# Degree scales computed in column chunks behind their own semaphore, and the stage orders of the "in" and "conv" phases rearranged on the Tensor, Scalar and Vector engines

A Trainium2 kernel in raw Bass, reviewed for correctness before it was run.

## The reference

~~~python
import numpy as np
import jax
import jax.numpy as jnp
def _softmax(x, axis=-1):
    return jax.nn.softmax(x, axis=axis)
def _gelu(x):
    return jax.nn.gelu(x, approximate=True)
def _silu(x):
    return jax.nn.silu(x)
def _sigmoid(x):
    return jax.nn.sigmoid(x)
def _layernorm(x, axis=-1, eps=1e-05):
    m = jnp.mean(x, axis=axis, keepdims=True)
    v = jnp.var(x, axis=axis, keepdims=True)
    return (x - m) / jnp.sqrt(v + eps)
def _scatter_add(tgt, idx, src, axis=0):
    return tgt.at[idx].add(src)
def _segment_sum(src, seg, n):
    return jax.ops.segment_sum(src, seg, n)
kernel_name = 'mk_gnn_preln_d4_gnn_r32_72e28a'
def setup_inputs(seed: int=0):
    np.random.seed(seed)
    _w = jnp.asarray
    def _rec_inputs():
        import jax
        import jax.numpy as jnp
        _gk = jax.random.key(seed)
        x = -0.0008691 + 1 * jax.random.normal(jax.random.fold_in(_gk, 1), (50000, 128), jnp.float32)
        src = jax.random.randint(jax.random.fold_in(_gk, 2), (50000,), 0, 50000, jnp.int32)
        dst = jax.random.randint(jax.random.fold_in(_gk, 3), (50000,), 0, 50000, jnp.int32)
        _o = jnp.argsort(dst, stable=True)
        src = src[_o]
        dst = dst[_o]
        return (x, src, dst)
    x, src, dst = _rec_inputs()
    def _L0_gnn_setup():
        import jax, jax.numpy as jnp
        import numpy as np
        N_NODES = 10000
        N_EDGES = 20000
        D = 128
        key = jax.random.key(seed)
        ks = jax.random.split(key, 8)
        x = jax.random.normal(ks[0], (N_NODES, D), dtype=jnp.float32)
        edge_index = jax.random.randint(ks[1], (2, N_EDGES), 0, N_NODES, dtype=jnp.int64)
        scale = 1.0 / np.sqrt(D)
        W0 = jax.random.normal(ks[2], (D, D), dtype=jnp.float32) * scale
        b0 = jax.random.normal(ks[3], (D,), dtype=jnp.float32) * scale
        W1 = jax.random.normal(ks[4], (D, D), dtype=jnp.float32) * scale
        b1 = jax.random.normal(ks[5], (D,), dtype=jnp.float32) * scale
        W2 = jax.random.normal(ks[6], (D, D), dtype=jnp.float32) * scale
        b2 = jax.random.normal(ks[7], (D,), dtype=jnp.float32) * scale
        return {'x': x, 'edge_index': edge_index, 'W0': W0, 'b0': b0, 'W1': W1, 'b1': b1, 'W2': W2, 'b2': b2}
    _L0_gnn_all = _L0_gnn_setup()
    _L0_gnn_in = {k: v for k, v in _L0_gnn_all.items() if k in ('W0', 'b0', 'W1', 'b1', 'W2', 'b2')}
    del _L0_gnn_all
    def _L1_gnn_setup():
        import jax, jax.numpy as jnp
        import numpy as np
        N_NODES = 3125
        N_EDGES = 20000
        D_FEAT = 128
        key = jax.random.key(seed)
        k1, k2, k3, k4 = jax.random.split(key, 4)
        x = jax.random.normal(k1, (N_NODES, D_FEAT), dtype=jnp.float32)
        edge_index = jax.random.randint(k2, (2, N_EDGES), 0, N_NODES, dtype=jnp.int64)
        W = jax.random.normal(k3, (D_FEAT, D_FEAT), dtype=jnp.float32) / np.sqrt(D_FEAT)
        W_self = jax.random.normal(k4, (D_FEAT, D_FEAT), dtype=jnp.float32) / np.sqrt(D_FEAT)
        return {'x': x, 'edge_index': edge_index, 'W': W, 'W_self': W_self}
    _L1_gnn_all = _L1_gnn_setup()
    _L1_gnn_in = {k: v for k, v in _L1_gnn_all.items() if k in ('W', 'W_self')}
    del _L1_gnn_all
    def _L2_gnn_setup():
        import jax, jax.numpy as jnp
        import numpy as np
        import math
        DIM = 128
        HEADS = 8
        HC = DIM // HEADS
        N = 50000
        E = 25000
        LEAKY_SLOPE = 0.2
        def _seg_softmax(logits, seg, n):
            m = jax.ops.segment_max(logits, seg, num_segments=n)
            m = jnp.where(jnp.isfinite(m), m, 0.0)
            e = jnp.exp(logits - m[seg])
            s = jax.ops.segment_sum(e, seg, num_segments=n)
            return e / jnp.maximum(s[seg], 1e-16)
        key = jax.random.key(seed)
        ks = jax.random.split(key, 20)
        sc = 1.0 / math.sqrt(DIM)
        inp = {'x': jax.random.normal(ks[0], (N, DIM), jnp.float32), 'edge_index': jax.random.randint(ks[1], (2, E), 0, N, jnp.int64), 'gat_w': jax.random.normal(ks[2], (DIM, DIM), jnp.float32) * sc, 'gat_att_src': jax.random.normal(ks[3], (HEADS, HC), jnp.float32) * sc, 'gat_att_dst': jax.random.normal(ks[4], (HEADS, HC), jnp.float32) * sc, 'gat_b': jnp.zeros((DIM,), jnp.float32), 'sage_wl': jax.random.normal(ks[5], (DIM, DIM), jnp.float32) * sc, 'sage_bl': jnp.zeros((DIM,), jnp.float32), 'sage_wr': jax.random.normal(ks[6], (DIM, DIM), jnp.float32) * sc, 'tr_wq': jax.random.normal(ks[7], (DIM, DIM), jnp.float32) * sc, 'tr_bq': jnp.zeros((DIM,), jnp.float32), 'tr_wk': jax.random.normal(ks[8], (DIM, DIM), jnp.float32) * sc, 'tr_bk': jnp.zeros((DIM,), jnp.float32), 'tr_wv': jax.random.normal(ks[9], (DIM, DIM), jnp.float32) * sc, 'tr_bv': jnp.zeros((DIM,), jnp.float32), 'tr_wskip': jax.random.normal(ks[10], (DIM, DIM), jnp.float32) * sc, 'tr_bskip': jnp.zeros((DIM,), jnp.float32), 'fus_w': jax.random.normal(ks[11], (3 * DIM, DIM), jnp.float32) * (1.0 / math.sqrt(3 * DIM)), 'fus_b': jnp.zeros((DIM,), jnp.float32), 'ln_g': jnp.ones((DIM,), jnp.float32), 'ln_b': jnp.zeros((DIM,), jnp.float32)}
        return inp
    _L2_gnn_all = _L2_gnn_setup()
    _L2_gnn_in = {k: v for k, v in _L2_gnn_all.items() if k in ('gat_w', 'gat_att_src', 'gat_att_dst', 'gat_b', 'sage_wl', 'sage_bl', 'sage_wr', 'tr_wq', 'tr_bq', 'tr_wk', 'tr_bk', 'tr_wv', 'tr_bv', 'tr_wskip', 'tr_bskip', 'fus_w', 'fus_b', 'ln_g', 'ln_b')}
    del _L2_gnn_all
    def _L3_gnn_setup():
        import jax, jax.numpy as jnp
        import numpy as np
        N = 3125
        E = 50000
        D_IN = 128
        D_H = 128
        D_OUT = 128
        key = jax.random.key(seed)
        ks = jax.random.split(key, 11)
        x = jax.random.normal(ks[0], (N, D_IN), dtype=jnp.float32)
        edge_index = jax.random.randint(ks[1], (2, E), 0, N, dtype=jnp.int32)
        s_in = 1.0 / np.sqrt(D_IN)
        s_h = 1.0 / np.sqrt(D_H)
        return {'x': x, 'edge_index': edge_index, 'W_neigh1': jax.random.uniform(ks[2], (D_H, D_IN), jnp.float32, -s_in, s_in), 'b_neigh1': jax.random.uniform(ks[3], (D_H,), jnp.float32, -s_in, s_in), 'W_self1': jax.random.uniform(ks[4], (D_H, D_IN), jnp.float32, -s_in, s_in), 'b_self1': jax.random.uniform(ks[5], (D_H,), jnp.float32, -s_in, s_in), 'W_neigh2': jax.random.uniform(ks[6], (D_OUT, D_H), jnp.float32, -s_h, s_h), 'b_neigh2': jax.random.uniform(ks[7], (D_OUT,), jnp.float32, -s_h, s_h), 'W_self2': jax.random.uniform(ks[8], (D_OUT, D_H), jnp.float32, -s_h, s_h), 'b_self2': jax.random.uniform(ks[9], (D_OUT,), jnp.float32, -s_h, s_h)}
    _L3_gnn_all = _L3_gnn_setup()
    _L3_gnn_in = {k: v for k, v in _L3_gnn_all.items() if k in ('W_neigh1', 'b_neigh1', 'W_self1', 'b_self1', 'W_neigh2', 'b_neigh2', 'W_self2', 'b_self2')}
    del _L3_gnn_all
    return {'x': x, 'src': src, 'dst': dst, 'L0_gnn_W0': _L0_gnn_in['W0'], 'L0_gnn_b0': _L0_gnn_in['b0'], 'L0_gnn_W1': _L0_gnn_in['W1'], 'L0_gnn_b1': _L0_gnn_in['b1'], 'L0_gnn_W2': _L0_gnn_in['W2'], 'L0_gnn_b2': _L0_gnn_in['b2'], 'L1_gnn_W': _L1_gnn_in['W'], 'L1_gnn_W_self': _L1_gnn_in['W_self'], 'L2_gnn_gat_w': _L2_gnn_in['gat_w'], 'L2_gnn_gat_att_src': _L2_gnn_in['gat_att_src'], 'L2_gnn_gat_att_dst': _L2_gnn_in['gat_att_dst'], 'L2_gnn_gat_b': _L2_gnn_in['gat_b'], 'L2_gnn_sage_wl': _L2_gnn_in['sage_wl'], 'L2_gnn_sage_bl': _L2_gnn_in['sage_bl'], 'L2_gnn_sage_wr': _L2_gnn_in['sage_wr'], 'L2_gnn_tr_wq': _L2_gnn_in['tr_wq'], 'L2_gnn_tr_bq': _L2_gnn_in['tr_bq'], 'L2_gnn_tr_wk': _L2_gnn_in['tr_wk'], 'L2_gnn_tr_bk': _L2_gnn_in['tr_bk'], 'L2_gnn_tr_wv': _L2_gnn_in['tr_wv'], 'L2_gnn_tr_bv': _L2_gnn_in['tr_bv'], 'L2_gnn_tr_wskip': _L2_gnn_in['tr_wskip'], 'L2_gnn_tr_bskip': _L2_gnn_in['tr_bskip'], 'L2_gnn_fus_w': _L2_gnn_in['fus_w'], 'L2_gnn_fus_b': _L2_gnn_in['fus_b'], 'L2_gnn_ln_g': _L2_gnn_in['ln_g'], 'L2_gnn_ln_b': _L2_gnn_in['ln_b'], 'L3_gnn_W_neigh1': _L3_gnn_in['W_neigh1'], 'L3_gnn_b_neigh1': _L3_gnn_in['b_neigh1'], 'L3_gnn_W_self1': _L3_gnn_in['W_self1'], 'L3_gnn_b_self1': _L3_gnn_in['b_self1'], 'L3_gnn_W_neigh2': _L3_gnn_in['W_neigh2'], 'L3_gnn_b_neigh2': _L3_gnn_in['b_neigh2'], 'L3_gnn_W_self2': _L3_gnn_in['W_self2'], 'L3_gnn_b_self2': _L3_gnn_in['b_self2']}
def reference(x, src, dst, L0_gnn_W0, L0_gnn_b0, L0_gnn_W1, L0_gnn_b1, L0_gnn_W2, L0_gnn_b2, L1_gnn_W, L1_gnn_W_self, L2_gnn_gat_w, L2_gnn_gat_att_src, L2_gnn_gat_att_dst, L2_gnn_gat_b, L2_gnn_sage_wl, L2_gnn_sage_bl, L2_gnn_sage_wr, L2_gnn_tr_wq, L2_gnn_tr_bq, L2_gnn_tr_wk, L2_gnn_tr_bk, L2_gnn_tr_wv, L2_gnn_tr_bv, L2_gnn_tr_wskip, L2_gnn_tr_bskip, L2_gnn_fus_w, L2_gnn_fus_b, L2_gnn_ln_g, L2_gnn_ln_b, L3_gnn_W_neigh1, L3_gnn_b_neigh1, L3_gnn_W_self1, L3_gnn_b_self1, L3_gnn_W_neigh2, L3_gnn_b_neigh2, L3_gnn_W_self2, L3_gnn_b_self2):
    import jax
    import jax.numpy as jnp
    def _L0_gnn_ref(x, edge_index, W0, b0, W1, b1, W2, b2):
        import jax, jax.numpy as jnp
        import numpy as np
        N_NODES = 10000
        N_EDGES = 20000
        D = 128
        n = x.shape[0]
        sl = jnp.arange(n, dtype=edge_index.dtype)
        ei = jnp.concatenate([edge_index, jnp.stack([sl, sl])], axis=1)
        row, col = (ei[0], ei[1])
        deg = jax.ops.segment_sum(jnp.ones(row.shape[0], x.dtype), col, num_segments=n)
        dinv = jnp.where(deg > 0, deg ** (-0.5), 0.0)
        norm = (dinv[row] * dinv[col])[:, None]
        for W, b in ((W0, b0), (W1, b1), (W2, b2)):
            h = jax.nn.relu(x @ W + b)
            msg = norm * h[row]
            x = jax.ops.segment_sum(msg, col, num_segments=n)
        return x
    def _L1_gnn_ref(x, edge_index, W, W_self):
        import jax, jax.numpy as jnp
        import numpy as np
        N_NODES = 3125
        N_EDGES = 20000
        D_FEAT = 128
        src = edge_index[0]
        tgt = edge_index[1]
        messages = jnp.take(x, src, axis=0) @ W
        aggr_out = jax.ops.segment_sum(messages, tgt, num_segments=x.shape[0])
        return aggr_out + x @ W_self
    def _L2_gnn_ref(x, edge_index, gat_w, gat_att_src, gat_att_dst, gat_b, sage_wl, sage_bl, sage_wr, tr_wq, tr_bq, tr_wk, tr_bk, tr_wv, tr_bv, tr_wskip, tr_bskip, fus_w, fus_b, ln_g, ln_b):
        import jax, jax.numpy as jnp
        import numpy as np
        import math
        DIM = 128
        HEADS = 8
        HC = DIM // HEADS
        N = 50000
        E = 25000
        LEAKY_SLOPE = 0.2
        def _seg_softmax(logits, seg, n):
            m = jax.ops.segment_max(logits, seg, num_segments=n)
            m = jnp.where(jnp.isfinite(m), m, 0.0)
            e = jnp.exp(logits - m[seg])
            s = jax.ops.segment_sum(e, seg, num_segments=n)
            return e / jnp.maximum(s[seg], 1e-16)
        n = x.shape[0]
        src, dst = (edge_index[0], edge_index[1])
        loop = jnp.arange(n, dtype=src.dtype)
        s2 = jnp.concatenate([src, loop])
        d2 = jnp.concatenate([dst, loop])
        h = (x @ gat_w).reshape(n, HEADS, HC)
        a_src = (h * gat_att_src).sum(-1)
        a_dst = (h * gat_att_dst).sum(-1)
        logits = jax.nn.leaky_relu(a_src[s2] + a_dst[d2], LEAKY_SLOPE)
        alpha = _seg_softmax(logits, d2, n)
        gat_out = jax.ops.segment_sum(alpha[:, :, None] * h[s2], d2, num_segments=n).reshape(n, DIM) + gat_b
        ones = jnp.ones(src.shape, x.dtype)
        deg = jax.ops.segment_sum(ones, dst, num_segments=n)
        nbr = jax.ops.segment_sum(x[src], dst, num_segments=n) / jnp.maximum(deg, 1.0)[:, None]
        sage_out = nbr @ sage_wl + sage_bl + x @ sage_wr
        sage_out = sage_out / jnp.maximum(jnp.linalg.norm(sage_out, axis=-1, keepdims=True), 1e-12)
        q = (x @ tr_wq + tr_bq).reshape(n, HEADS, HC)
        k = (x @ tr_wk + tr_bk).reshape(n, HEADS, HC)
        v = (x @ tr_wv + tr_bv).reshape(n, HEADS, HC)
        t_logits = (q[dst] * k[src]).sum(-1) / math.sqrt(HC)
        t_alpha = _seg_softmax(t_logits, dst, n)
        tr_out = jax.ops.segment_sum(t_alpha[:, :, None] * v[src], dst, num_segments=n).reshape(n, DIM)
        tr_out = tr_out + x @ tr_wskip + tr_bskip
        concat = jnp.concatenate([gat_out, sage_out, tr_out], axis=-1)
        out = concat @ fus_w + fus_b
        mu = out.mean(-1, keepdims=True)
        var = ((out - mu) ** 2).mean(-1, keepdims=True)
        return (out - mu) / jnp.sqrt(var + 1e-05) * ln_g + ln_b
    def _L3_gnn_ref(x, edge_index, W_neigh1, b_neigh1, W_self1, b_self1, W_neigh2, b_neigh2, W_self2, b_self2):
        import jax, jax.numpy as jnp
        import numpy as np
        N = 3125
        E = 50000
        D_IN = 128
        D_H = 128
        D_OUT = 128
        src, dst = (edge_index[0], edge_index[1])
        n = x.shape[0]
        deg = jax.ops.segment_sum(jnp.ones(src.shape[0], x.dtype), dst, num_segments=n)
        inv_deg = 1.0 / jnp.maximum(deg, 1.0)
        def agg(h):
            return jax.ops.segment_sum(h[src], dst, num_segments=n) * inv_deg[:, None]
        h1 = agg(x) @ W_neigh1.T + b_neigh1 + x @ W_self1.T + b_self1
        h1 = jax.nn.relu(h1)
        h2 = agg(h1) @ W_neigh2.T + b_neigh2 + h1 @ W_self2.T + b_self2
        return h2
    edge_index = jnp.stack([src, dst])
    h = jnp.maximum(_layernorm(x, axis=-1), 0.0)
    x = x + _L0_gnn_ref(h, edge_index, L0_gnn_W0, L0_gnn_b0, L0_gnn_W1, L0_gnn_b1, L0_gnn_W2, L0_gnn_b2)
    h = jnp.maximum(_layernorm(x, axis=-1), 0.0)
    x = x + _L1_gnn_ref(h, edge_index, L1_gnn_W, L1_gnn_W_self)
    h = jnp.maximum(_layernorm(x, axis=-1), 0.0)
    x = x + _L2_gnn_ref(h, edge_index, L2_gnn_gat_w, L2_gnn_gat_att_src, L2_gnn_gat_att_dst, L2_gnn_gat_b, L2_gnn_sage_wl, L2_gnn_sage_bl, L2_gnn_sage_wr, L2_gnn_tr_wq, L2_gnn_tr_bq, L2_gnn_tr_wk, L2_gnn_tr_bk, L2_gnn_tr_wv, L2_gnn_tr_bv, L2_gnn_tr_wskip, L2_gnn_tr_bskip, L2_gnn_fus_w, L2_gnn_fus_b, L2_gnn_ln_g, L2_gnn_ln_b)
    h = jnp.maximum(_layernorm(x, axis=-1), 0.0)
    x = x + _L3_gnn_ref(h, edge_index, L3_gnn_W_neigh1, L3_gnn_b_neigh1, L3_gnn_W_self1, L3_gnn_b_self1, L3_gnn_W_neigh2, L3_gnn_b_neigh2, L3_gnn_W_self2, L3_gnn_b_self2)
    return x
_drawn_inputs = setup_inputs
def setup_inputs(seed=0):
    import zlib
    import numpy as np
    out = dict(_drawn_inputs(seed))
    spreads = {'L2_gnn_gat_b': (0.0, 0.1),
     'L2_gnn_sage_bl': (0.0, 0.8),
     'L2_gnn_tr_bq': (0.0, 2.0),
     'L2_gnn_tr_bk': (0.0, 2.0),
     'L2_gnn_tr_bv': (0.0, 0.1),
     'L2_gnn_tr_bskip': (0.0, 0.1),
     'L2_gnn_fus_b': (0.0, 0.1),
     'L2_gnn_ln_g': (1.0, 0.2),
     'L2_gnn_ln_b': (0.0, 0.1)}
    factors = {'L2_gnn_gat_att_src': 3.434,
     'L2_gnn_gat_att_dst': 21.4,
     'L3_gnn_b_neigh1': 4.019,
     'L3_gnn_b_self1': 3.531,
     'L2_gnn_sage_wl': 3.102}
    for name, (base, spread) in spreads.items():
        noise = np.random.default_rng([zlib.crc32(name.encode()), seed]).standard_normal(out[name].shape)
        drawn = base * np.exp(spread * noise) if base else spread * noise
        out[name] = jnp.asarray(drawn.astype(out[name].dtype))
    for name, factor in factors.items():
        out[name] = (out[name] * factor).astype(out[name].dtype)
    return out
~~~

## The kernel before

This version passed the check below.

Parts that the change does not touch are left out, as marked.

~~~python
from contextlib import ExitStack, contextmanager
import numpy as np
import concourse.bass as bass
from concourse import mybir
P = 128
D = 128
N = 50000
E = 50000
HEADS = 8
HC = D // HEADS
QUAD = 4
BODY = 4
COLS = 392
NQ = COLS // QUAD
TURNS = NQ // BODY
STEP = QUAD * BODY
END_TILE = (COLS - 1) % STEP
ROWS = P * COLS
QA = D + 2 * HEADS
SW = 3 * D + 4 * HEADS
R_, X_, M_, S_ = 0, 2 * D, 3 * D, 3 * D + 2 * HEADS
PROJ = 3 * D + HEADS
NEG = -1.0e30
EPS = 1e-5
MATS = ["W0", "W1", "W2", "L1_W", "L1_Wself", "gat_w", "gat_wT", "sage_wl", "sage_wr", "wq", "wqT", "wk",
        "wv", "wskipT", "F1", "F2", "F3", "Wn1T", "Ws1T", "Wn2T", "Ws2T", "gat_b_col", "bskip_col",
        "bq_col"]
VECS = ["b0", "b1", "b2", "sage_bl", "bq", "fus_b", "ln_g", "ln_b", "bv", "bn1", "bs1", "bn2", "bs2"]
PHASES = [("in", None), ("edge", "g0"), ("gcn", 1), ("edge", "g1"), ("gcn", 2), ("edge", "g2"), ("gcn_out", None),
          ("edge", "h1"), ("conv", None), ("attend", "h2"), ("fuse", None), ("edge", "h3"), ("sage1", None),
          ("edge", "h4"), ("sage2", None)]
COUNTS = {
# ... lines 33 to 72 left out
GATHERS = dict(edge=64, gcn=64, gcn_out=64, conv=64, attend=128, fuse=64, sage1=64, sage2=64)
LOADS = dict(gcn=16, gcn_out=16, conv=16, fuse=16, sage1=16, sage2=16)
RES_LOADS = {"in": 16, "gcn_out": 16, "conv": 16, "fuse": 16, "sage2": 16}
STORES = dict(
# ... lines 77 to 80 left out
CREDIT = 10 * BODY
# ... lines 82 to 88 left out
def gnn_kernel(nc, a, out):
    f32, f16, i32 = mybir.dt.float32, mybir.dt.float16, mybir.dt.int32
    ALU, ACT, AX = mybir.AluOpType, mybir.ActivationFunctionType, mybir.AxisListType
    ctx = ExitStack()
    def sb(name, shape, dt=f32):
        return ctx.enter_context(nc.sbuf_tensor(name, shape, dt))
    def sem(name):
        return ctx.enter_context(nc.semaphore(name))
    def dram(name, rows, width):
        return nc.dram_tensor(name, (rows, width), f32).ap()
    with ctx:
# ... lines 100 to 134 left out
        G = sb("G", [P, STEP, D])
# ... lines 136 to 139 left out
        ST = sb("ST", [P, STEP, SW])
        QG = sb("QG", [P, STEP, QA])
        XT = sb("XT", [P, 2, QUAD * D])
        XU = sb("XU", [P, BODY, QUAD * D])
        XV = sb("XV", [P, 3, QUAD * D])
# ... lines 145 to 152 left out
        WE = sb("WE", [P, PROJ])
        WQA = sb("WQA", [P, QA])
        BQA = sb("BQA", [P, QA])
        WSELF = sb("WSELF", [P, D + HEADS])
# ... lines 157 to 180 left out
        lnb = sb("lnb", [P, 1])
        t_f = [L1[:, :, :].rearrange("p c f -> p (c f)")[:, k * COLS:(k + 1) * COLS] for k in range(5)]
        t_i = QG[:, :, :].rearrange("p c f -> p (c f)")[:, 0:COLS].bitcast(i32)
        cm = L1[:, :, :].rearrange("p c f -> p (c f)")[:, 0:2 * HEADS * P].rearrange("p (h q) -> p h q", h=2 * HEADS)
        cmT = L2[:, :, :].rearrange("p c f -> p (c f)")[:, 0:2 * HEADS * P].rearrange("p (h q) -> p h q", h=2 * HEADS)
        rsv = O1[:, :, :].rearrange("p c f -> p (c f)")[:, 0:2 * HEADS * (HC + 1)].rearrange(
            "p (h e) -> p h e", h=2 * HEADS)
        fixrow = O2[:, :, :].rearrange("p c f -> p (c f)")[:, 0:SW]
        fixtmp = O2[:, :, :].rearrange("p c f -> p (c f)")[:, 512:512 + SW]
        mc = O2[:, :, :].rearrange("p c f -> p (c f)")[:, 1024:1024 + 6 * 16].rearrange("p (k h) -> p k h", k=6)
        bank = ctx.enter_context(nc.psum_tensor("bank", [P, 8, 512], f32))
# ... lines 192 to 196 left out
            return bank[:, 4 + 2 * (b % 2) + h, :].rearrange("p (c f) -> p c f", c=2)
        S = {n: sem(n) for n in COUNTS}
        gathered = [sem(f"gathered{b}") for b in range(BODY)]
        loaded = [sem(f"own_loaded{b}") for b in range(BODY)]
        res_loaded = [sem(f"residual_loaded{b}") for b in range(BODY)]
        stored = {n: [sem(f"{n}_stored{b}") for b in range(BODY)] for n in STORES}
        s_const = sem("constants")
        s_pool = sem("pool_setup")
        s_poolw = sem("pool_waited")
        s_dvew = sem("vector_waited")
        s_spw = sem("sync_waited")
        s_actw = sem("scalar_waited")
        s_zero = sem("zero_rows")
        s_onehot = sem("onehot")
        s_hist = sem("histogram")
        s_prep = sem("setup_product")
        s_prepd = sem("setup_vector")
        s_dve = sem("vector_step")
        s_act = sem("scalar_step")
        s_carry_p = sem("carry_product")
        s_carry_v = sem("carry_vector")
        s_carry_d = sem("carry_stored")
        s_fixg = sem("fix_gathered")
        s_acarry = sem("carry_weights")
        s_cgap = sem("carry_gaps")
        BLK, DEG, TOTALS, DIAG, SETUP_END = 4, 20, 25, 32, 53
        def mat(name):
            return mats[:, MATS.index(name), :]
        def vec(name):
            return vecs[:, VECS.index(name), :]
        def over_quad(row):
            return row.unsqueeze(1).to_broadcast([P, QUAD, row.shape[-1]])
        def quad(t, b):
            return t[:, QUAD * b:QUAD * (b + 1), :]
        def per_col(t, i, b):
            return t[:, bass.ds(STEP * i + QUAD * b, QUAD)].unsqueeze(2).to_broadcast([P, QUAD, D])
        def reach(name, f, i, b, part=1):
            c = COUNTS[name][PHASES[f][0]]
# ... lines 235 to 244 left out
        def slot_stored(eng, name, f, i, b):
            eng.wait_ge(stored[name][b], slot_done(STORES[name], f, i - 1, b))
        def run(eng, stages):
            deepest = max(lag for _, lag in stages)
            peeled = max(1, -(-deepest // BODY))
# ... lines 250 to 269 left out
        def _(sp):
# ... lines 271 to 283 left out
            for f in range(len(PHASES)):
# ... lines 285 to 311 left out
                def load_residual(i, b):
                    load(L2, residual, residual_reader, res_loaded, i, b)
                def store_of(name, t, d, maker):
                    def go(i, b):
                        sp.wait_ge(S[maker], reach(maker, f, i, b, COUNTS[maker][k]))
                        sp.sem_inc(s_spw, 1)
                        sp.dma_start(cols(d)[:, bass.ds(STEP * i + QUAD * b, QUAD), :], quad(t, b))\
                          .then_inc(stored[name][b], 16)
                    return go
                run(sp, [(load_own, 0)] * (own is not None)
                    + [(load_residual, 2 if k == "fuse" else 0)] * (residual is not None)
                    + [(store_of(*spec), lag + 2) for *spec, lag in stores])
            all_stored(sp, len(PHASES))
        @block.gpsimd
        def _(pool):
            for t, val in ((ones, 1.0), (eps, EPS), (zero16, 0.0), (lnb, 10.0 * float(np.log(2.0)))):
                pool.memset(t[:], val).then_inc(s_pool, 1)
            pool.memset(src_i[:, COLS:], 0).then_inc(s_pool, 1)
            pool.memset(dst_i[:, COLS:], 0).then_inc(s_pool, 1)
            pool.memset(last_i[:, COLS:], 0).then_inc(s_pool, 1)
            pool.wait_ge(s_prepd, DEG)
            pool.wait_ge(s_pool, 7)
            pool.memset(t_f[4], -0.5).then_inc(s_pool, 1)
            pool.wait_ge(s_pool, 8)
            pool.tensor_tensor(dinv[:, :], t_f[1], t_f[4], ALU.pow).then_inc(s_pool, 1)
            def gather(dest, table, index):
                return pool.indirect_dma_start(
                    out=dest, out_offset=None, in_=table, in_offset=bass.IndirectOffsetOnAxis(ap=index, axis=0))
            waits = 0
            carries = 0
            for f in range(len(PHASES)):
                k, what = PHASES[f]
                if k == "in":
                    continue
                all_stored(pool, f)
                if k not in ("edge", "attend"):
                    pool.wait_ge(s_carry_d, 16 * carries)
                readers = {"edge": ["summed"], "gcn": ["transposed"], "gcn_out": ["x_ready"],
                           "conv": ["transposed"], "attend": ["state_ready"], "fuse": ["parts_transposed"],
                           "sage1": ["transposed"], "sage2": ["transposed"]}[k]
                def step(i, b):
                    pool.wait_ge(S["idx"], reach("idx", f, i, b))
                    if k == "attend":
                        pool.wait_ge(S["idx2"], reach("idx2", f, i, b))
                    for r in readers:
                        ring = BODY - 1 if k == "edge" else BODY
                        pool.wait_ge(S[r], freed(r, f, i, b, ring))
                    if k == "edge":
                        slot_stored(pool, "table", f, i, b)
                    pool.sem_inc(s_poolw, 1)
                    for c in range(QUAD):
                        t = QUAD * b + c
# ... lines 364 to 372 left out
                if k == "edge":
                    carries += 1
                    all_stored(pool, f + 1)
                    pool.wait_ge(s_carry_v, carries)
                    pool.indirect_dma_start(
                        out=sums, out_offset=bass.IndirectOffsetOnAxis(ap=first_end[:, 0:1], axis=0),
                        in_=carry[:, :], in_offset=None, compute_op=ALU.add).then_inc(s_carry_d, 16)
                if k == "attend":
                    carries += 1
                    all_stored(pool, f + 1)
                    gather(fixrow, states, first_end[:, 0:1]).then_inc(s_fixg, 16)
                    pool.wait_ge(s_carry_v, carries)
                    pool.indirect_dma_start(
                        out=states, out_offset=bass.IndirectOffsetOnAxis(ap=first_end[:, 0:1], axis=0),
                        in_=fixrow, in_offset=None).then_inc(s_carry_d, 16)
        @block.tensor
        def _(pe):
# ... lines 390 to 392 left out
            pe.wait_ge(s_const, 16 * (len(consts) + 2))
            pe.wait_ge(s_pool, 4)
            product(bank[:, 0, 0:COLS], zero16[:, :], iota[:, 0:COLS], True, False).then_inc(s_hist, 1)
            with pe.Fori(0, COLS // 16) as i:
# ... lines 397 to 421 left out
            for f in range(len(PHASES)):
# ... lines 423 to 429 left out
                def transposes(dest, tile, signal):
                    for c in range(QUAD):
                        ins = nc.tensor.transpose(dest[:, c * D:(c + 1) * D], tile(c), ident[:, :])
                    ins.then_inc(signal, 1)
                def first(i, b):
                    p = b % 2
                    if k == "in":
# ... lines 437 to 445 left out
                    if k in ("conv", "sage1", "sage2", "fuse"):
                        pe.wait_ge(loaded[b], slot_done(LOADS, f, i, b))
                        pe.wait_ge(S["xu_ready"], freed("xu_ready", f, i, b, 1 if k in ("fuse", "conv") else 2))
                        transposes(bank[:, 1 if k in ("fuse", "conv") else 2 + p, :], lambda c: L1[:, QUAD * b + c, :],
                                   S["own_transposed"])
                def second(i, b):
                    p = b % 2
                    pe.wait_ge(S["xt_ready"], reach("xt_ready", f, i, b))
# ... lines 454 to 466 left out
                    ins.then_inc(S["product"], 1)
                def h_transpose(i, b):
                    pe.wait_ge(S["h_ready"], reach("h_ready", f, i, b))
                    pe.wait_ge(S["ht_ready"], freed("ht_ready", f, i, b, 1))
                    transposes(bank[:, 2, :], lambda c: O1[:, QUAD * b + c, :], S["h_transposed"])
                def h_product(i, b):
                    pe.wait_ge(S["ht_ready"], reach("ht_ready", f, i, b))
                    pe.wait_ge(S["qa_ready"], freed("qa_ready", f, i, b, 1))
# ... lines 475 to 500 left out
                def own_h(i, b):
                    pe.wait_ge(S["self_used"], freed("self_used", f, i, b, 1))
                    for c in range(QUAD):
                        w = slice(c * D, (c + 1) * D)
                        ins = product(bank[:, 2, w], XU[:, b, w], mat("gat_w"))
                    ins.then_inc(S["own_h"], 1)
# ... lines 507 to 516 left out
                def fuse_product(i, b):
                    pe.wait_ge(S["parts_ready"], reach("parts_ready", f, i, b, 3))
                    pe.wait_ge(S["normed"], freed("normed", f, i, b, 1))
                    for c in range(QUAD):
                        w = slice(c * D, (c + 1) * D)
                        product(bank[:, 7, w], row0[:, :], c0[:, :], True, False)
                        product(bank[:, 7, w], XU[:, b, w], WS3[:, :], False, False)
                        product(bank[:, 7, w], XV[:, 0, w], mat("F1"), False, False)
                        product(bank[:, 7, w], XV[:, 1, w], mat("F3"), False, False)
                        ins = product(bank[:, 7, w], XV[:, 2, w], mat("F2"), False, True)
                    ins.then_inc(S["fused"], 1)
                if k == "in":
                    run(pe, [(second, 3), (first, 2)])
                elif k in ("gcn", "sage1", "sage2"):
                    run(pe, [(second, 1), (first, 0)])
                elif k == "conv":
                    run(pe, [(second, 1), (h_transpose, 3), (h_product, 4), (first, 0)])
                elif k == "attend":
                    run(pe, [(project, 1), (first, 0)])
                    carries += 1
                    pe.wait_ge(s_acarry, 1)
                    for n in range(4):
                        ins = product(bank[:, n, :], ones[:, :],
                                      cm[:, 4 * n:4 * n + 4, :].rearrange("p h q -> p (h q)"))
                    ins.then_inc(s_carry_p, 1)
                    pe.wait_ge(s_acarry, 2)
                    for n in range(2 * HEADS):
                        ins = nc.tensor.transpose(bank[:, n // 4, (n % 4) * P:(n % 4 + 1) * P], cm[:, n, :], ident[:, :])
                    ins.then_inc(s_carry_p, 1)
# ... lines 546 to 550 left out
                elif k == "fuse":
                    run(pe, [(fuse_product, 3), (gat_and_tr, 2), (first, 0), (sage_part, 2), (own_h, 1),
                             (logits_and_sage, 0)])
        @block.scalar
        def _(act):
            act.preload_act_table_set("natural_log_exp_and_others")
            act.wait_ge(s_pool, 4)
            for f in range(len(PHASES)):
                k, what = PHASES[f]
                def copy(dest, source, waits, signal):
                    for w in waits:
                        act.wait_ge(*w)
                    nc.scalar.activation(dest, source, ACT.Copy).then_inc(signal, 1)
                def copies(i, b):
                    p = b % 2
                    user = {"attend": "proj1"}.get(k, "product")
# ... lines 567 to 574 left out
                def rstd_of(mvt, rst, n=""):
                    def go(i, b):
                        p = b % 2
                        act.wait_ge(S["stats" + n], reach("stats" + n, f, i, b))
                        nc.scalar.activation(rst[:, p, 0, :], mvt[:, p, :, 1], ACT.Ln, bias=eps[:, 0:1])\
                          .then_inc(S["rstd_steps" + n], 1)
                        act.wait_ge(S["rstd_steps" + n], reach("rstd_steps" + n, f, i, b))
                        nc.scalar.activation(rst[:, p, 1, :], rst[:, p, 0, :], ACT.Exp, scale=-0.5)\
                          .then_inc(S["rstd" + n], 1)
                    return go
                rstd = rstd_of(mv, rs)
                def relu_of(source, rst, nmt, n=""):
                    def go(i, b):
                        p = b % 2
                        act.wait_ge(S["shift" + n], reach("shift" + n, f, i, b))
                        if k == "in":
                            act.wait_ge(S["transposed"], freed("transposed", f, i, b, BODY))
                        else:
                            slot_stored(act, "table", f, i, b)
                        if k == "conv":
                            act.wait_ge(S["h_transposed"], freed("h_transposed", f, i, b, BODY))
                        dest = O2 if k == "in" else O1
                        for c in range(QUAD):
# ... lines 598 to 601 left out
                relu = relu_of(L2 if k == "in" else O2, rs, nm)
                def h_copy(i, b):
                    copy(XV[:, b % 2, :], bank[:, 2, :],
                         [(S["h_transposed"], reach("h_transposed", f, i, b)),
                          (S["qa_product"], freed("qa_product", f, i, b, 2))], S["ht_ready"])
                def exp_of(h):
                    def go(i, b):
                        act.wait_ge(S[f"gaps{h}"], reach(f"gaps{h}", f, i, b))
                        back = f"back_steps{h}"
                        act.wait_ge(S[back], freed(back, f, i, b, 1))
                        if h == 1:
                            act.wait_ge(S["state_ready"], freed("state_ready", f, i, b, 1))
                        nc.scalar.activation(exps[:, h, :, :], gaps[:, h, :, :], ACT.Exp).then_inc(S[f"exps{h}"], 1)
                    return go
                def self_exp(i, b):
                    act.wait_ge(S["self_gaps"], reach("self_gaps", f, i, b))
                    nc.scalar.activation(sexp[:, b % 2, :, :], sgap[:, b % 2, :, :], ACT.Exp)\
                      .then_inc(S["self_exps"], 1)
                def squares(i, b):
                    p = b % 2
                    act.wait_ge(S["sage_biased"], reach("sage_biased", f, i, b))
                    for c in range(QUAD):
                        if c:
                            act.wait_ge(S["sage_squares"], reach("sage_squares", f, i, b, c))
                        nc.scalar.activation(sq[:, :], sage[:, p, c, :], ACT.Square,
                                             accum_out=ss[:, p, 0, c:c + 1]).then_inc(S["sage_squares"], 1)
                def norm(i, b):
                    p = b % 2
                    act.wait_ge(S["sage_floor"], reach("sage_floor", f, i, b))
                    nc.scalar.activation(ss[:, p, 1, :], ss[:, p, 1, :], ACT.Ln, scale=float(2 ** 20))\
                      .then_inc(S["sage_log"], 1)
                    act.wait_ge(S["sage_log"], reach("sage_log", f, i, b))
                    nc.scalar.activation(ss[:, p, 2, :], ss[:, p, 1, :], ACT.Exp, scale=-0.5, bias=lnb[:, 0:1])\
                      .then_inc(S["sage_norm"], 1)
                def part_copy(n):
# ... lines 637 to 641 left out
                def mean(i, b):
                    act.wait_ge(gathered[b], slot_done(GATHERS, f, i, b))
                    act.sem_inc(s_actw, 1)
                    for c in range(QUAD):
                        x = ST[:, QUAD * b + c, X_:X_ + D]
                        ins = nc.scalar.activation(x, x, ACT.Copy,
                                                   scale=invdeg[:, bass.ds(STEP * i + QUAD * b + c, 1)])
                    ins.then_inc(S["agg_ready"], 1)
                def normed(i, b):
                    p = b % 2
                    act.wait_ge(S["shift"], reach("shift", f, i, b))
                    act.wait_ge(S["x_ready"], freed("x_ready", f, i, b, 2))
                    for c in range(QUAD):
                        ins = nc.scalar.activation(zn[:, p, c, :], bank[:, 7, c * D:(c + 1) * D], ACT.Identity,
                                                   bias=nm[:, p, c:c + 1], scale=rs[:, p, 1, c:c + 1])
                    ins.then_inc(S["normed"], 1)
                if k == "in":
                    run(act, [(relu, 1), (copies, 2), (rstd, 0)])
                elif k in ("gcn", "sage1", "sage2"):
                    run(act, [(copies, 0)])
                elif k == "gcn_out":
                    run(act, [(relu, 1), (rstd, 0)])
                elif k == "conv":
                    run(act, [(relu, 2), (h_copy, 3), (copies, 0), (rstd, 1)])
                elif k == "attend":
                    run(act, [(exp_of(0), 1), (copies, 0), (exp_of(1), 1)])
                    act.wait_ge(s_cgap, 1)
                    nc.scalar.activation(cm, cm, ACT.Exp).then_inc(s_act, 1)
                    act.wait_ge(s_cgap, 2)
                    nc.scalar.activation(mc[:, 2:4, :], mc[:, 2:4, :], ACT.Exp).then_inc(s_act, 1)
                elif k == "fuse":
                    run(act, [(part_copy(2), 3), (normed, 4), (norm, 2), (rstd_of(mv2, rs2, "2"), 5),
                              (relu_of(O2, rs2, nm2, "2"), 6), (squares, 1), (mean, 0), (self_exp, 1),
                              (part_copy(0), 2), (part_copy(1), 2), (copies, 0), (rstd, 3)])
        @block.vector
        def _(dve):
            V = nc.vector
# ... lines 679 to 705 left out
            def onehots(col, c):
                V.tensor_scalar(oh_hi[:, c, :], iota[:, 0:P], hi[:, col:col + 1] if isinstance(col, int)
                                else hi[:, bass.ds(col, 1)], None, ALU.is_equal).then_inc(s_onehot, 1)
                V.tensor_scalar(oh_lo[:, c, :], iota[:, :], lo[:, col:col + 1] if isinstance(col, int)
                                else lo[:, bass.ds(col, 1)], None, ALU.is_equal).then_inc(s_onehot, 1)
            for c in range(16):
                onehots(c, c)
# ... lines 713 to 753 left out
            prep(V.tensor_copy(WQA[:, D:D + HEADS], bank[:, 1, 16:16 + HEADS]))
            prep(V.tensor_scalar(WQA[:, D + HEADS:QA], bank[:, 1, 48:48 + HEADS], scale, None, ALU.mult))
            prep(V.tensor_scalar(BQA[:, 0:D], vec("bq"), scale, None, ALU.mult))
            prep(V.memset(BQA[:, D:D + HEADS], 0.0))
            prep(V.tensor_scalar(BQA[:, D + HEADS:QA], bank[:, 1, 64:64 + HEADS], scale, None, ALU.mult))
            prep(V.tensor_copy(WSELF[:, 0:D], mat("sage_wr")))
            prep(V.tensor_copy(WSELF[:, D:D + HEADS], bank[:, 1, 32:32 + HEADS]))
            prep(V.tensor_copy(WS3[:, :], bank[:, 2, 0:D]))
            prep(V.tensor_tensor(c0[:, :], bank[:, 3, 0:D], vec("fus_b"), ALU.add))
            prep(V.tensor_tensor(bsum[:, 0, :], vec("bn1"), vec("bs1"), ALU.add))
            prep(V.tensor_tensor(bsum[:, 1, :], vec("bn2"), vec("bs2"), ALU.add))
            assert steps[0] == SETUP_END
            dve.wait_ge(s_pool, 9)
            carries = 0
            carry_products = 0
            local = [0]
            def did(ins):
                local[0] += 1
                ins.then_inc(s_dve, 1)
                dve.wait_ge(s_dve, local[0])
            for f in range(len(PHASES)):
                k, what = PHASES[f]
                index = src_i if k in ("edge", "attend") else last_i
                def stage_indices(i, b):
                    dve.wait_ge(gathered[b], slot_done(GATHERS, f, i, b))
                    copy_indices(i + 1, b)
                def copy_indices(i, b):
                    w = bass.ds(STEP * i + QUAD * b, QUAD)
                    t = slice(QUAD * b, QUAD * (b + 1))
                    V.tensor_scalar(stage[:, t], index[:, w], 0, None, ALU.add).then_inc(S["idx"], 1)
                    if k == "attend":
                        V.tensor_scalar(stage2[:, t], dst_i[:, w], 0, None, ALU.add).then_inc(S["idx2"], 1)
                if k != "in":
                    dve.wait_ge(S["idx"], before("idx", f))
                    for b in range(BODY):
                        copy_indices(0, b)
                def product_bank(b):
                    return bank[:, 4 + b % 2, :].rearrange("p (c f) -> p c f", c=QUAD)
                def sample(i, b, source, bstt, n=""):
                    user = "normed" if k == "fuse" and not n else "h_ready"
                    dve.wait_ge(S[user], freed(user, f, i, b, 2))
                    for c in range(QUAD):
                        V.bn_stats(bstt[:, b % 2, c, :], source[:, c, :]).then_inc(S["norm_steps" + n], 1)
                def moments(i, b, mvt, bstt, n=""):
                    dve.wait_ge(S["norm_steps" + n], reach("norm_steps" + n, f, i, b, QUAD))
                    dve.sem_inc(s_dvew, 1)
                    for c in range(QUAD):
                        ins = V.bn_aggr(mvt[:, b % 2, c, :], bstt[:, b % 2, c, :])
                    ins.then_inc(S["stats" + n], 1)
                def stats(i, b, source):
                    sample(i, b, source, bst)
                    moments(i, b, mv, bst)
                def shift(i, b, mvt=mv, rst=rs, nmt=nm, n=""):
                    p = b % 2
                    dve.wait_ge(S["rstd" + n], reach("rstd" + n, f, i, b))
                    V.scalar_tensor_tensor(out=nmt[:, p, :], in0=mvt[:, p, :, 1 - 1], scalar=-1.0, in1=rst[:, p, 1, :],
                                           op0=ALU.mult, op1=ALU.mult).then_inc(S["shift" + n], 1)
                def sums_of(i, b):
                    stage_indices(i, b)
                    for c in range(QUAD):
                        t = QUAD * b + c
                        dve.wait_ge(S["summed"], reach("summed", f, i, b, c))
                        V.scalar_tensor_tensor(out=G[:, t, :], in0=G[:, prior_tiles(b, c), :],
                                               scalar=same[:, bass.ds(STEP * i + t, 1)], in1=G[:, t, :],
                                               op0=ALU.mult, op1=ALU.add).then_inc(S["summed"], 1)
                def in_stats(i, b):
                    dve.wait_ge(res_loaded[b], slot_done(RES_LOADS, f, i, b))
                    stats(i, b, quad(L2, b))
                def aggregate(i, b):
                    stage_indices(i, b)
                    g = quad(G, b)
                    if k in ("gcn", "gcn_out"):
                        dve.wait_ge(loaded[b], slot_done(LOADS, f, i, b))
                        V.tensor_tensor(g, g, quad(L1, b), ALU.add).then_inc(S["agg_steps"], 1)
                        dve.wait_ge(S["agg_steps"], reach("agg_steps", f, i, b, 1))
                        if k == "gcn":
                            V.tensor_tensor(g, g, per_col(dinv, i, b), ALU.mult).then_inc(S["agg_ready"], 1)
                            return
                        slot_stored(dve, "residual", f, i, b)
                        dve.wait_ge(S["h_ready"], freed("h_ready", f, i, b, BODY))
                        dve.wait_ge(res_loaded[b], slot_done(RES_LOADS, f, i, b))
                        for c in range(QUAD):
                            t = QUAD * b + c
                            ins = V.scalar_tensor_tensor(out=O2[:, t, :], in0=G[:, t, :],
                                                         scalar=dinv[:, bass.ds(STEP * i + t, 1)], in1=L2[:, t, :],
                                                         op0=ALU.mult, op1=ALU.add)
                        ins.then_inc(S["x_ready"], 1)
                        dve.wait_ge(S["x_ready"], reach("x_ready", f, i, b))
                        stats(i, b, quad(O2, b))
                    elif k in ("sage1", "sage2"):
                        V.tensor_tensor(g, g, per_col(invdeg, i, b), ALU.mult).then_inc(S["agg_ready"], 1)
                def post(i, b):
                    o = quad(O1, b)
                    bias = {"in": lambda: vec("b0"), "gcn": lambda: vec(f"b{what}"), "sage1": lambda: bsum[:, 0, :],
                            "sage2": lambda: bsum[:, 1, :]}[k]()
                    dve.wait_ge(S["product"], reach("product", f, i, b))
                    slot_stored(dve, "table", f, i, b)
                    V.tensor_tensor(o, product_bank(b), over_quad(bias), ALU.add).then_inc(S["biased"], 1)
                    dve.wait_ge(S["biased"], reach("biased", f, i, b))
                    if k in ("in", "gcn"):
                        ins = V.scalar_tensor_tensor(out=o, in0=o, scalar=0.0, in1=per_col(dinv, i, b),
                                                     op0=ALU.max, op1=ALU.mult)
                    elif k == "sage1":
                        ins = V.tensor_scalar(o, o, 0.0, None, ALU.max)
                    else:
                        dve.wait_ge(res_loaded[b], slot_done(RES_LOADS, f, i, b))
                        ins = V.tensor_tensor(o, o, quad(L2, b), ALU.add)
                    ins.then_inc(S["out_ready"], 1)
                def conv_x(i, b):
                    dve.wait_ge(S["product"], reach("product", f, i, b))
                    dve.wait_ge(res_loaded[b], slot_done(RES_LOADS, f, i, b))
                    slot_stored(dve, "residual", f, i, b)
                    dve.wait_ge(S["h_ready"], freed("h_ready", f, i, b, BODY))
                    V.tensor_tensor(quad(O2, b), product_bank(b), quad(L2, b), ALU.add).then_inc(S["x_ready"], 1)
                    dve.wait_ge(S["x_ready"], reach("x_ready", f, i, b))
                    stats(i, b, quad(O2, b))
                    V.tensor_tensor(quad(ST, b)[:, :, 0:D], quad(O2, b), over_quad(vec("ln_b")), ALU.add)\
                     .then_inc(S["based"], 1)
                def conv_qa(i, b):
                    dve.wait_ge(S["qa_product"], reach("qa_product", f, i, b))
                    slot_stored(dve, "qa", f, i, b)
                    V.tensor_tensor(quad(QG, b), wide67[:, :, 0:QA], over_quad(BQA[:, :]), ALU.add)\
                     .then_inc(S["qa_ready"], 1)
                def heads(t):
# ... lines 878 to 986 left out
                H = bank[:, 2, :].rearrange("p (c f) -> p c f", c=QUAD)
                SL = wide34[:, :, D:D + HEADS]
                FUSED = bank[:, 7, :].rearrange("p (c f) -> p c f", c=QUAD)
# ... lines 990 to 1062 left out
                def fused_sample(i, b):
                    dve.wait_ge(S["fused"], reach("fused", f, i, b))
                    sample(i, b, FUSED, bst)
                def fused_moments(i, b):
                    moments(i, b, mv, bst)
                def fused_gain(i, b):
                    z = zn[:, b % 2, :, :]
                    dve.wait_ge(S["normed"], reach("normed", f, i, b))
                    V.tensor_tensor(z, z, over_quad(vec("ln_g")), ALU.mult).then_inc(S["x3_steps"], 1)
                def fused_x(i, b):
                    dve.wait_ge(S["x3_steps"], reach("x3_steps", f, i, b, 1))
                    slot_stored(dve, "residual", f, i, b)
                    dve.wait_ge(res_loaded[b], slot_done(RES_LOADS, f, i, b))
                    V.tensor_tensor(quad(O2, b), zn[:, b % 2, :, :], quad(L2, b), ALU.add).then_inc(S["x_ready"], 1)
                def x_sample(i, b):
                    dve.wait_ge(S["x_ready"], reach("x_ready", f, i, b))
                    sample(i, b, quad(O2, b), bst2, "2")
                def x_moments(i, b):
                    moments(i, b, mv2, bst2, "2")
                def shift2(i, b):
                    shift(i, b, mv2, rs2, nm2, "2")
                if k == "in":
                    run(dve, [(in_stats, 0), (shift, 1), (post, 4)])
                elif k == "edge":
                    run(dve, [(sums_of, 0)])
                    carries += 1
                    carry_products += 1
                    if carries > 1:
                        dve.wait_ge(s_carry_d, 16 * (carries - 1))
                    dve.wait_ge(s_carry_p, carry_products)
                    V.tensor_copy(carry[:, :], bank[:, 0, 0:D]).then_inc(s_carry_v, 1)
                elif k in ("gcn", "sage1", "sage2"):
                    run(dve, [(post, 2), (aggregate, 0)])
                elif k == "gcn_out":
                    run(dve, [(aggregate, 0), (shift, 1)])
                elif k == "conv":
                    run(dve, [(shift, 2), (conv_x, 1), (conv_qa, 4), (stage_indices, 0)])
                elif k == "fuse":
                    run(dve, [(sum_scale, 2), (shift2, 6), (shift, 4), (sum_self, 2), (sum_floor, 2),
                              (sum_inverse, 2), (self_weights, 2), (tr_divide, 2), (gat_divide, 2), (sage_bias, 1),
                              (self_leak, 1), (own_weighted, 2), (fused_gain, 4), (self_logit, 1), (sage_scale, 2),
                              (self_max, 1), (gat_add, 2), (fused_x, 4), (self_gap, 1), (stage_indices, 0),
                              (fused_sample, 3), (floor, 1), (x_sample, 4), (fused_moments, 3), (x_moments, 4)])
                elif k == "attend":
                    run(dve, [(attend_pairs, 1), (stage_indices, 0)])
                    attend_first(NQ // BODY, NQ % BODY, front=False)
                    carries += 1
                    HH = 2 * HEADS
                    end = ST[:, END_TILE, :]
# ... lines 1112 to 1148 left out
def kernel(**inputs):
# ... lines 1150 to 1171 left out
    arrays = {
# ... lines 1173 to 1180 left out
        "iota": np.tile(np.arange(COLS, dtype=np.float16), (P, 1)),
# ... lines 1182 to 1186 left out
    for name, arr in arrays.items():
        arr = np.ascontiguousarray(arr)
        feed["in_" + name] = arr
        args[name] = nc.dram_tensor("in_" + name, arr.shape, mybir.dt.from_np(arr.dtype), kind="ExternalInput").ap()
    out = nc.dram_tensor("out_0", (ROWS, D), mybir.dt.float32, kind="ExternalOutput").ap()
# ... lines 1192 to 1195 left out
~~~

## The change

The first phase should no longer wait for the whole `dinv` power on GpSimd. That work is cut into 16-column chunks, and the Vector engine waits only for the chunk a quad needs. In "in" and "conv" the stages are reordered, with lags moved in "in", so that each engine first issues work whose inputs are already there. Splitting `in_stats` and `post` in two lets other Vector work fill the gap between a producer and its same-engine consumer.

~~~diff
--- before.py
+++ after.py
@@ -205,8 +205,9 @@
         s_poolw = sem("pool_waited")
         s_dvew = sem("vector_waited")
         s_spw = sem("sync_waited")
         s_actw = sem("scalar_waited")
+        s_dinv = sem("degree_scales")
         s_zero = sem("zero_rows")
         s_onehot = sem("onehot")
         s_hist = sem("histogram")
         s_prep = sem("setup_product")
@@ -332,9 +333,13 @@
             pool.wait_ge(s_prepd, DEG)
             pool.wait_ge(s_pool, 7)
             pool.memset(t_f[4], -0.5).then_inc(s_pool, 1)
             pool.wait_ge(s_pool, 8)
-            pool.tensor_tensor(dinv[:, :], t_f[1], t_f[4], ALU.pow).then_inc(s_pool, 1)
+            with pool.Fori(0, TURNS) as i:
+                w = bass.ds(STEP * i, STEP)
+                pool.tensor_tensor(dinv[:, w], t_f[1][:, w], t_f[4][:, w], ALU.pow).then_inc(s_dinv, 1)
+            w = slice(STEP * TURNS, COLS)
+            pool.tensor_tensor(dinv[:, w], t_f[1][:, w], t_f[4][:, w], ALU.pow).then_inc(s_dinv, 1)
             def gather(dest, table, index):
                 return pool.indirect_dma_start(
                     out=dest, out_offset=None, in_=table, in_offset=bass.IndirectOffsetOnAxis(ap=index, axis=0))
             waits = 0
@@ -525,13 +530,13 @@
                         product(bank[:, 7, w], XV[:, 1, w], mat("F3"), False, False)
                         ins = product(bank[:, 7, w], XV[:, 2, w], mat("F2"), False, True)
                     ins.then_inc(S["fused"], 1)
                 if k == "in":
-                    run(pe, [(second, 3), (first, 2)])
+                    run(pe, [(first, 3), (second, 4)])
                 elif k in ("gcn", "sage1", "sage2"):
                     run(pe, [(second, 1), (first, 0)])
                 elif k == "conv":
-                    run(pe, [(second, 1), (h_transpose, 3), (h_product, 4), (first, 0)])
+                    run(pe, [(second, 1), (h_transpose, 3), (first, 0), (h_product, 4)])
                 elif k == "attend":
                     run(pe, [(project, 1), (first, 0)])
                     carries += 1
                     pe.wait_ge(s_acarry, 1)
@@ -655,15 +660,15 @@
                         ins = nc.scalar.activation(zn[:, p, c, :], bank[:, 7, c * D:(c + 1) * D], ACT.Identity,
                                                    bias=nm[:, p, c:c + 1], scale=rs[:, p, 1, c:c + 1])
                     ins.then_inc(S["normed"], 1)
                 if k == "in":
-                    run(act, [(relu, 1), (copies, 2), (rstd, 0)])
+                    run(act, [(copies, 3), (relu, 1), (rstd, 0)])
                 elif k in ("gcn", "sage1", "sage2"):
                     run(act, [(copies, 0)])
                 elif k == "gcn_out":
                     run(act, [(relu, 1), (rstd, 0)])
                 elif k == "conv":
-                    run(act, [(relu, 2), (h_copy, 3), (copies, 0), (rstd, 1)])
+                    run(act, [(copies, 0), (relu, 2), (h_copy, 3), (rstd, 1)])
                 elif k == "attend":
                     run(act, [(exp_of(0), 1), (copies, 0), (exp_of(1), 1)])
                     act.wait_ge(s_cgap, 1)
                     nc.scalar.activation(cm, cm, ACT.Exp).then_inc(s_act, 1)
@@ -762,9 +767,8 @@
             prep(V.tensor_tensor(c0[:, :], bank[:, 3, 0:D], vec("fus_b"), ALU.add))
             prep(V.tensor_tensor(bsum[:, 0, :], vec("bn1"), vec("bs1"), ALU.add))
             prep(V.tensor_tensor(bsum[:, 1, :], vec("bn2"), vec("bs2"), ALU.add))
             assert steps[0] == SETUP_END
-            dve.wait_ge(s_pool, 9)
             carries = 0
             carry_products = 0
             local = [0]
             def did(ins):
@@ -815,11 +819,13 @@
                         dve.wait_ge(S["summed"], reach("summed", f, i, b, c))
                         V.scalar_tensor_tensor(out=G[:, t, :], in0=G[:, prior_tiles(b, c), :],
                                                scalar=same[:, bass.ds(STEP * i + t, 1)], in1=G[:, t, :],
                                                op0=ALU.mult, op1=ALU.add).then_inc(S["summed"], 1)
-                def in_stats(i, b):
+                def in_sample(i, b):
                     dve.wait_ge(res_loaded[b], slot_done(RES_LOADS, f, i, b))
-                    stats(i, b, quad(L2, b))
+                    sample(i, b, quad(L2, b), bst)
+                def in_moments(i, b):
+                    moments(i, b, mv, bst)
                 def aggregate(i, b):
                     stage_indices(i, b)
                     g = quad(G, b)
                     if k in ("gcn", "gcn_out"):
@@ -841,17 +847,20 @@
                         dve.wait_ge(S["x_ready"], reach("x_ready", f, i, b))
                         stats(i, b, quad(O2, b))
                     elif k in ("sage1", "sage2"):
                         V.tensor_tensor(g, g, per_col(invdeg, i, b), ALU.mult).then_inc(S["agg_ready"], 1)
-                def post(i, b):
-                    o = quad(O1, b)
+                def post_bias(i, b):
                     bias = {"in": lambda: vec("b0"), "gcn": lambda: vec(f"b{what}"), "sage1": lambda: bsum[:, 0, :],
                             "sage2": lambda: bsum[:, 1, :]}[k]()
                     dve.wait_ge(S["product"], reach("product", f, i, b))
                     slot_stored(dve, "table", f, i, b)
-                    V.tensor_tensor(o, product_bank(b), over_quad(bias), ALU.add).then_inc(S["biased"], 1)
+                    V.tensor_tensor(quad(O1, b), product_bank(b), over_quad(bias), ALU.add).then_inc(S["biased"], 1)
+                def post_scale(i, b):
+                    o = quad(O1, b)
                     dve.wait_ge(S["biased"], reach("biased", f, i, b))
                     if k in ("in", "gcn"):
+                        if k == "in":
+                            dve.wait_ge(s_dinv, i + 1)
                         ins = V.scalar_tensor_tensor(out=o, in0=o, scalar=0.0, in1=per_col(dinv, i, b),
                                                      op0=ALU.max, op1=ALU.mult)
                     elif k == "sage1":
                         ins = V.tensor_scalar(o, o, 0.0, None, ALU.max)
@@ -1081,9 +1090,9 @@
                     moments(i, b, mv2, bst2, "2")
                 def shift2(i, b):
                     shift(i, b, mv2, rs2, nm2, "2")
                 if k == "in":
-                    run(dve, [(in_stats, 0), (shift, 1), (post, 4)])
+                    run(dve, [(shift, 1), (in_sample, 0), (post_scale, 4), (in_moments, 0), (post_bias, 3)])
                 elif k == "edge":
                     run(dve, [(sums_of, 0)])
                     carries += 1
                     carry_products += 1
@@ -1091,13 +1100,13 @@
                         dve.wait_ge(s_carry_d, 16 * (carries - 1))
                     dve.wait_ge(s_carry_p, carry_products)
                     V.tensor_copy(carry[:, :], bank[:, 0, 0:D]).then_inc(s_carry_v, 1)
                 elif k in ("gcn", "sage1", "sage2"):
-                    run(dve, [(post, 2), (aggregate, 0)])
+                    run(dve, [(post_bias, 2), (post_scale, 2), (aggregate, 0)])
                 elif k == "gcn_out":
                     run(dve, [(aggregate, 0), (shift, 1)])
                 elif k == "conv":
-                    run(dve, [(shift, 2), (conv_x, 1), (conv_qa, 4), (stage_indices, 0)])
+                    run(dve, [(stage_indices, 0), (shift, 2), (conv_x, 1), (conv_qa, 4)])
                 elif k == "fuse":
                     run(dve, [(sum_scale, 2), (shift2, 6), (shift, 4), (sum_self, 2), (sum_floor, 2),
                               (sum_inverse, 2), (self_weights, 2), (tr_divide, 2), (gat_divide, 2), (sage_bias, 1),
                               (self_leak, 1), (own_weighted, 2), (fused_gain, 4), (self_logit, 1), (sage_scale, 2),
~~~

## The check

The check is the build for the chip, then a run in the instruction-level simulator with its race detector on. The run must end, and the outputs must be finite and agree with the reference within bounds. The ways it can end:

A. it passes
B. a data race: two accesses to the same memory (SBUF, PSUM or DRAM) that nothing orders, a PSUM bank conflict among them
C. a semaphore race: a wait that different increments can meet, or an increment or clear that is not ordered with a wait and can change what the wait sees
D. deadlock or hang: instructions wait on each other for ever, whether the build finds the cycle, the simulator stops, or the run times out
E. NaN or inf turns up in an output or on the way
F. wrong values: finite, but they differ from the reference by more than the check allows
G. a read of memory that was never written or still holds another tile's data, or an access out of bounds
H. the build refuses the kernel: no space, an operand or instruction that the hardware rules do not allow, or a check of the builder such as low-precision accumulation
I. the chip stops the program with an error

## The review, before the run

Let step n be one pass over an engine's stage list, with each stage working on quad n minus its lag.

**Chunked `dinv`.** NQ = 98 and TURNS = 24, so the loop writes columns 0..383 in 24 increments. The tail writes 384..391 and brings `s_dinv` to 25. Quad (i, b) reads columns 16i+4b..+3 and waits `s_dinv, i + 1`. The last quads, 96 and 97, have i = 24 and wait for 25. Counts and columns match. Only GpSimd increments this semaphore, and partial waits on a GpSimd chain already exist (`act.wait_ge(s_pool, 4)`).

**Removed `dve.wait_ge(s_pool, 9)`.** It also ordered the padding memsets of `src_i`, `dst_i` and `last_i` before Vector reads. That order survives: GpSimd passes `wait_ge(s_pool, 8)` before the first `s_dinv` increment, and Vector waits on `s_dinv` before any "edge" phase. `s_pool` now stops at 8, and no visible wait asks for more.

**L1 under `t_f[1]` and `t_f[4]`.** GpSimd may now read these during "in". "in" has no entry in `LOADS`, so L1 is next written in "gcn". By then the "in" tables are stored, and the last of them needed `s_dinv` = 25. Safe.

**Phase "in", deadlock.**
- Vector(n): shift(n-1), sample(n), scale(n-4), moments(n), bias(n-3).
- Scalar(n): copies(n-3), relu(n-1), rstd(n).
- Tensor(n): first(n-3), second(n-4).

The tightest edge is bias(n-3), which needs second(n-3) in Tensor(n+1). That sits behind first(n-2), which needs relu(n-2) in Scalar(n-1). It also needs copies(n-3), the first stage of Scalar(n), which needs first(n-3) in Tensor(n). Scalar(n-1) needs only shift and moments from Vector(n-1). Nothing leads back to Vector(n), so there is no cycle. A product bank is freed by bias(n-5) or scale(n-5), both before Vector(n).

bias(n-3) also waits for store(n-7). With store lag L, that needs relu(n-11+L), which is early enough for L ≤ 10. A store lag that follows the stage's own 4 gives L = 6.

**Phase "in", buffers.** sample(q) waits `h_ready` of q-2. That covers moments, rstd, shift and relu of q-2, and therefore `bst`, `mv`, `rs` and `nm`. XT has two slots guarded by `product`. O1 has four slots: bias(q) waits the store of q-4, and scale(q) waits `biased` of q. first(q+1) now precedes second(q), but they write different banks.

**Phase "conv", deadlock.**
- Tensor(n): second(n-1), h_transpose(n-3), first(n), h_product(n-4).
- Scalar(n): copies(n), relu(n-2), h_copy(n-3), rstd(n-1).
- Vector(n): stage_indices(n), shift(n-2), conv_x(n-1), conv_qa(n-4).

copies(n) needs first(n), which sits behind h_transpose(n-3). That needs relu(n-3) and h_copy(n-4), both in Scalar(n-1).

stage_indices(n) waits for gather n, which needs indices from Vector(n-4) and `transposed` of n-4. Neither comes from step n.

h_product(n-4) now sits behind first(n), hence behind SP's load n. The stores SP issues before that load need conv_qa from step n-1 or earlier, which holds for L ≥ 4; a lag of 4 gives 6.

**Phase "conv", buffers.** first writes banks 0 and 1, h_transpose bank 2, second banks 4 and 5, h_product banks 6 and 7. Their free-waits are unchanged. `stage` is still rewritten only after its gather lands, and the next gather waits on `idx`.

**Other.** For gcn and sage, bias then scale at lag 2 is the old `post`. Peeling stays at 1 turn for lags 3 and 4. One extra semaphore is cheap. The values computed are identical, so numerics do not move.

Least trust: bias(n-3) at the end of the "in" step, whose chain crosses three engines and leans on waits in `first` and `second` that are not shown. Next is a possible hidden user of `s_pool` = 9.

A 87%, B 4%, C 2%, D 4%, E 0.5%, F 0.5%, G 0.5%, H 1%, I 0.5%.

Forecast: A

## The result

The version passed the check.

## Why

This is read with step n taken as one pass over an engine's stage list in list order. The body of `run` is left out, so that reading is assumed. The passing run agrees with it.

**Chunked `dinv`.** `with pool.Fori(0, TURNS) as i:` gives 24 increments for columns 0..383, and the tail `slice(STEP * TURNS, COLS)` covers 384..391 and makes 25. The last two quads, 96 and 97, have i = 24, and `dve.wait_ge(s_dinv, i + 1)` asks them for 25. The later reads of `dinv` that are shown are on the same Vector engine, after that wait. Without the tail, Vector would wait at 24 for ever. With `i` in place of `i + 1`, each quad would read a chunk that nothing orders before it. Neither slip was run.

**The wait removed at `s_pool` = 9.** GpSimd passes `pool.wait_ge(s_pool, 8)` before any `s_dinv` increment. The index padding memsets are therefore still ordered before Vector's later reads. `t_f[1]` and `t_f[4]` lie in `L1`, which "in" does not load. "gcn" comes after tables whose last quad needed `s_dinv` at 25.

**Split `post`.** Scale reads and overwrites what bias wrote on the same engine, and `dve.wait_ge(S["biased"], reach("biased", f, i, b))` still stands between them. In gcn and sage both have lag 2 with bias listed first. Listed the other way round, Vector would wait for an increment from its own later instruction (not run).

**Split `in_stats`.** `moments` keeps its wait on `norm_steps`. `sample` still waits `h_ready` of two quads back, which covers the two slots of `bst`, `mv`, `rs` and `nm`.

**Order in "in".** Vector ends step n with bias(n-3). It needs second(n-3), in Tensor(n+1) behind first(n-2), which needs relu(n-2) in Scalar(n-1). It also needs copies(n-3), now the first stage of Scalar(n), which needs first(n-3) in Tensor(n). The Scalar work before that needs nothing from Vector later than Vector(n-1). At bias lag 1, Vector(n) would need copies(n-1) in Scalar(n+2), behind relu(n), which needs shift(n) in Vector(n+1). That is a cycle (not run).

**Order in "conv".** On Tensor, h_transpose(n-3) stands before first(n). On Scalar, copies(n) now stands before relu(n-2). Copies waits for first, and h_transpose waits for relu(n-3) and h_copy(n-4), both issued in Scalar(n-1), so the chain moves back a step. With h_transpose at lag 2 it would need relu(n-2), behind copies(n), which waits for first(n), behind that same h_transpose: deadlock (not run). h_product(n-4) now follows first(n), but first(n) depends on a gather and a load that, by the waits shown, need nothing from it.

The formulas and operands are unchanged, and an elementwise power cut into 16-column pieces and an 8-column tail gives the same values.

The pass does not show how much slack the orders have. The store lags, the bank waits in `second`, most of `copies` and part of `first` are left out; that they are sufficient is inferred from the pass. No timing is shown, so any gain in speed is open.

## On a chip

The SBUF page says that a Vector instruction with two SBUF inputs and a GpSimd instruction that reads SBUF take turns on a shared port under an exclusive lock. The `dinv` power can now overlap Vector's work in phase "in", whose scale step reads `o` and `dinv`, so speed on a chip is open, while the order of data still rests on the semaphores. How closely a chip's `ALU.pow` matches the simulator's is supported by nothing shown.

## The review in hindsight

The forecast was right. Two steps decided it. One was the count of 24 loop increments plus a tail against `s_dinv, i + 1`. The other was following each cross-engine wait back to an earlier step, for example "That needs relu(n-3) and h_copy(n-4), both in Scalar(n-1)". Asking what else the dropped `s_pool` wait had protected, and finding the padding memsets, closed the least visible risk.

One ranking is open to question. Under phase "in" the review calls bias(n-3) "the tightest edge", and it trusts that edge least of all. By the visible waits, bias could sit at lag 2 and still form no cycle: Vector(n) would need copies(n-2) in Scalar(n+1) and relu(n-1) in Scalar(n), which rest on shift and moments already issued in Vector(n). In "conv", by contrast, h_transpose has no such room, since lag 2 meets the new place of copies and deadlocks. The review traced that edge correctly but did not note that it has the smaller margin. Neither variant was run.

## What to carry to other kernels

When stages of a software pipeline are reordered, write each engine's list for one step and follow every wait to the step and place of its producer. Where the chain returns to the engine it started from, it must reach an earlier step or an earlier place, and the edges that would form a cycle at one lag less deserve the first look. When a coarse wait is replaced by a finer one, list everything the old wait ordered, and count the tail chunk. When a producer and its consumer on one engine are split into two stages, keep the semaphore wait between them; the VectorE page reports that program order alone gave stale reads between two consecutive Vector instructions.
